# A change to a kernel

A Trainium2 kernel in raw Bass. Each change is traced through the code before it is run; then its result is given, and at the end why.

## The inputs

From the reference program:

~~~python
kernel_name = 'mk_sandwich_d1_jaxref_r8_128839'
_drawn_inputs = setup_inputs
def setup_inputs(seed: int=0):
    np.random.seed(seed)
    _w = jnp.asarray
    def _L0_attn_setup():
        import jax, jax.numpy as jnp
        import numpy as np
        INFTY_APPROX = 1e+30
        ROTARY_BASE = 10000.0
        ATTN_SCALE = 1.0 / 128.0
        def rope(x):
            T, D = (x.shape[-2], x.shape[-1])
            half = D // 2
            pos = jnp.arange(T, dtype=jnp.float32)[:, None]
            freqs = jnp.power(ROTARY_BASE, -jnp.arange(half, dtype=jnp.float32) / half)[None, :]
            rad = pos * freqs
            cos = jnp.cos(rad).astype(x.dtype)
            sin = jnp.sin(rad).astype(x.dtype)
            even, odd = jnp.split(x, 2, axis=-1)
            r_even = even * cos - odd * sin
            r_odd = even * sin + odd * cos
            return jnp.concatenate([r_even, r_odd], axis=-1)
        key = jax.random.key(seed)
        ks = jax.random.split(key, 5)
        B, T, M, H, D = (2, 256, 256, 16, 128)
        stddev = M ** (-0.5)
        return {'x': jax.random.normal(ks[0], (B, T, M), dtype=jnp.float32), 'wq': stddev * jax.random.normal(ks[1], (M, H, D), dtype=jnp.float32), 'wk': stddev * jax.random.normal(ks[2], (M, H, D), dtype=jnp.float32), 'wv': stddev * jax.random.normal(ks[3], (M, H, D), dtype=jnp.float32), 'wo': stddev * jax.random.normal(ks[4], (H, D, M), dtype=jnp.float32)}
    _L0_attn_in = _L0_attn_setup()
    def _L0_ffn_setup():
        import jax, jax.numpy as jnp
        import numpy as np
        ALPHA = 1.702
        LIMIT = 7.0
        TOP_K = 4
        B, S, H = (1, 128, 256)
        E, D = (16, 256)
        key = jax.random.key(seed)
        ks = jax.random.split(key, 7)
        s = 0.02
        return {'hidden_states': jax.random.normal(ks[0], (B, S, H), dtype=jnp.float32), 'router_weight': jax.random.normal(ks[1], (E, H), dtype=jnp.float32) * s, 'router_bias': jax.random.normal(ks[2], (E,), dtype=jnp.float32) * s, 'gate_up_proj': jax.random.normal(ks[3], (E, H, 2 * D), dtype=jnp.float32) * s, 'gate_up_proj_bias': jax.random.normal(ks[4], (E, 2 * D), dtype=jnp.float32) * s, 'down_proj': jax.random.normal(ks[5], (E, D, H), dtype=jnp.float32) * s, 'down_proj_bias': jax.random.normal(ks[6], (E, H), dtype=jnp.float32) * s}
    _L0_ffn_in = _L0_ffn_setup()
    _d = {'L0_attn_x': _L0_attn_in['x'], 'L0_attn_wq': _L0_attn_in['wq'], 'L0_attn_wk': _L0_attn_in['wk'], 'L0_attn_wv': _L0_attn_in['wv'], 'L0_attn_wo': _L0_attn_in['wo'], 'L0_ffn_router_weight': _L0_ffn_in['router_weight'], 'L0_ffn_router_bias': _L0_ffn_in['router_bias'], 'L0_ffn_gate_up_proj': _L0_ffn_in['gate_up_proj'], 'L0_ffn_gate_up_proj_bias': _L0_ffn_in['gate_up_proj_bias'], 'L0_ffn_down_proj': _L0_ffn_in['down_proj'], 'L0_ffn_down_proj_bias': _L0_ffn_in['down_proj_bias']}
    _x0 = _d['L0_attn_x']
    _d['L0_attn_x'] = jax.random.normal(jax.random.fold_in(jax.random.key(seed), 1), (4, 256, 256), dtype=_x0.dtype)
    del _x0
    return _d
def setup_inputs(seed=0):
    import zlib
    import numpy as np
    out = dict(_drawn_inputs(seed))
    spreads = {}
    factors = {}
    for name, (base, spread) in spreads.items():
        noise = np.random.default_rng([zlib.crc32(name.encode()), seed]).standard_normal(out[name].shape)
        drawn = base * np.exp(spread * noise) if base else spread * noise
        out[name] = jnp.asarray(drawn.astype(out[name].dtype))
    for name, factor in factors.items():
        out[name] = (out[name] * factor).astype(out[name].dtype)
    return out
~~~

## The kernel

This version passes the check below. Parts that the changes do not touch are left out, as marked.

~~~python
from contextlib import ExitStack
import numpy as np
import concourse.bass as bass
from concourse import mybir
F32 = mybir.dt.float32
F32R = mybir.dt.float32r
ALU = mybir.AluOpType
ACT = mybir.ActivationFunctionType
AX_X = mybir.AxisListType.X
P = 128
B, T, M = 4, 256, 256
H, D = 16, 128
E, DF, TOP = 16, 256, 4
N = B * T
KM = M // P
TILES = N // P
HALF = N // 2
GROUPS = H // 2
PAIRS = 2 * B
QK_CHUNKS = 8
EPS = 1e-5
NEG = -1e30
ALPHA, LIMIT = 1.702, 7.0
SENTINEL = -3.0e38
FILL = 3.0e38
# ... lines 26 to 29 left out
def block_kernel(nc, x_d, wq_d, wk_d, wv_d, wo_d, rw_d, rb_d, gu_d, gub_d, dn_d, dnb_d,
                 rope_cos_d, rope_sin_d, mask_d, ident_d, out_d):
    ctx = ExitStack()
    with ctx:
        def sb(name, shape, dt=F32):
            return ctx.enter_context(nc.sbuf_tensor(name, shape, dt))
        def sem(name):
            return ctx.enter_context(nc.semaphore(name))
        x = sb("x", [P, TILES, M])
        xn = sb("xn", [P, TILES, M])
        xT_h = sb("xT_h", [P, KM, N], F32R)
        xT_l = sb("xT_l", [P, KM, N], F32R)
        attn = sb("attn", [P, TILES, M])
        moe = sb("moe", [P, TILES, M])
        rope_cos = sb("rope_cos", [P, T])
        rope_sin = sb("rope_sin", [P, T])
        mask = sb("mask", [P, T])
        ident = sb("ident", [P, P])
# ... lines 48 to 79 left out
        gub_rows = sb("gub_rows", [2 * E, 2 * P])
        gate_bias = sb("gate_bias", [P, 2 * E])
        up_bias = sb("up_bias", [P, 2 * E])
        dnb = sb("dnb", [E, M])
        gate = sb("gate", [P, 2, HALF])
        glu = sb("glu", [P, 2, HALF])
        up = sb("up", [P, 2, HALF])
        act = sb("act", [P, 2, HALF])
        actT_h = sb("actT_h", [P, 2, N], F32R)
        actT_l = sb("actT_l", [P, 2, N], F32R)
        rw = sb("rw", [E, M])
        rwT_h = sb("rwT_h", [P, KM, E], F32R)
        rwT_l = sb("rwT_l", [P, KM, E], F32R)
        rb = sb("rb", [P, E])
        logits = sb("logits", [P, TILES, E + 8])
        best = sb("best", [P, TILES, 8])
        top1 = sb("top1", [P, TILES])
        marked = sb("marked", [P, TILES, E + 8])
        chosen = sb("chosen", [P, TILES, E])
        shifted = sb("shifted", [P, TILES, E])
        expo = sb("expo", [P, TILES, E])
        weight = sb("weight", [P, TILES, E])
        wsum = sb("wsum", [P, TILES])
        wrec = sb("wrec", [P, TILES])
        route = sb("route", [P, TILES, E])
        routeT = sb("routeT", [E, N])
        bank = [ctx.enter_context(nc.psum_tensor(f"bank{i}", [P, 512], F32)) for i in range(8)]
        ps_qk = bank[0:2]
        ps_s, ps_pT, ps_oT, ps_v = bank[2:6]
        ps_r = bank[6:8]
# ... lines 110 to 116 stand in the diff
        dma_o = [sem(f"dma_o{a}") for a in range(2)]
        dma_gu = sem("dma_gu")
        dma_dn = sem("dma_dn")
        dma_out = sem("dma_out")
        pool_const = sem("pool_const")
        pool_rstd = sem("pool_rstd")
# ... lines 123 to 126 left out
        pool_gu = [sem(f"pool_gu{r}") for r in range(2)]
        pool_dn = sem("pool_dn")
        pool_act = sem("pool_act")
        act_xT = sem("act_xT")
        act_swap = sem("act_swap")
# ... lines 132 to 140 left out
        act_glu = sem("act_glu")
        act_act = sem("act_act")
        act_small = sem("act_small")
        dve_stat = sem("dve_stat")
        dve_var = sem("dve_var")
        dve_xn = sem("dve_xn")
        dve_x1 = sem("dve_x1")
        dve_xT = sem("dve_xT")
# ... lines 149 to 154 left out
        dve_attn = sem("dve_attn")
        dve_small = sem("dve_small")
        dve_route = sem("dve_route")
        dve_routeT = sem("dve_routeT")
        dve_gate = sem("dve_gate")
        dve_up = sem("dve_up")
        dve_act = sem("dve_act")
        dve_moe = sem("dve_moe")
        dve_out = sem("dve_out")
        pe_xT = sem("pe_xT")
# ... lines 165 to 170 left out
        pe_small = sem("pe_small")
        pe_logits = sem("pe_logits")
        pe_routeT = sem("pe_routeT")
# ... lines 174 to 181 stand in the diff
        wq_cols = wq_d.rearrange("(k p) h d -> h p k d", p=P)
        wk_cols = wk_d.rearrange("(k p) h d -> h p k d", p=P)
        wv_cols = wv_d.rearrange("(k p) (g a) d -> g p k (a d)", p=P, a=2)
        gu_rows = gu_d.rearrange("e (k p) c -> e p k c", p=P)
        dn_rows = dn_d.rearrange("e (k p) m -> e p k m", p=P)
        block = ctx.enter_context(nc.Block())
        @block.sync
        def _(sp):
# ... lines 190 to 196 stand in the diff
            def load_v(g):
                sp.dma_start(raw_v[:, :, :], wv_cols[g]).then_inc(dma_v, 16)
# ... lines 199 to 209 stand in the diff
            sp.dma_start(rb[:, :], rb_d.partition_broadcast(P)).then_inc(dma_small, 16)
            sp.dma_start(gub_rows[:, :], gub_d.rearrange("e (r c) -> (e r) c", r=2)).then_inc(dma_small, 16)
            sp.dma_start(dnb[:, :], dnb_d).then_inc(dma_small, 16)
            with sp.Fori(1, GROUPS) as g:
                sp.wait_ge(pool_qk[0], g)
                load_qk(0, g)
                sp.wait_ge(pool_qk[1], g)
                load_qk(1, g)
                sp.wait_ge(pool_v, g)
                load_v(g)
                sp.wait_ge(pool_o[1], g)
                load_o(1, g)
                sp.wait_ge(pool_o[0], g)
                load_o(0, g)
            sp.dma_start(raw_gu[:, :, :], gu_rows[0]).then_inc(dma_gu, 16)
            sp.dma_start(raw_dn[:, :, :], dn_rows[0]).then_inc(dma_dn, 16)
            with sp.Fori(1, E) as e:
                sp.wait_ge(pool_gu[0], e)
                sp.wait_ge(pool_gu[1], e)
# ... lines 229 to 238 stand in the diff
            pool.memset(attn[:, :, :], 0.0).then_inc(pool_const, 1)
            pool.memset(logits[:, :, E:E + 8], SENTINEL).then_inc(pool_const, 1)
            pool.wait_ge(pool_const, 1)
            def power(n, a, b):
                pool.wait_ge(dve_var, n + 1)
                pool.tensor_tensor(rstd[:, a:b], var_eps[:, a:b], minus_half[:, a:b], ALU.pow).then_inc(pool_rstd, 1)
            def low(out, raw, high, ready, n, done):
                pool.wait_ge(ready, n)
                pool.tensor_tensor(out, raw, high.bitcast(F32), ALU.subtract).then_inc(done, 1)
# ... lines 248 to 271 left out
            for u in range(4):
                power(u, 2 * u, 2 * u + 2)
                if u == 0:
# ... lines 275 to 281 stand in the diff
                    low_v(0)
                if n == 2:
                    low_o(0, 0)
            with pool.Fori(0, GROUPS - 1) as g:
                for p in range(PAIRS):
                    slot(g, p, False)
            for p in range(PAIRS):
                slot(GROUPS - 1, p, True)
            def gu_view(r):
                return raw_gu[:, :, :].rearrange("p k (d s) -> p k s d", s=2)[:, :, :, r * P:(r + 1) * P]
            def low_gu(r, e):
# ... lines 293 to 327 stand in the diff
                return sc.activation(out, in_, ACT.Copy)
            def high_qk(a, g, free=True):
                sc.wait_ge(dma_qk[a], 32 * g + 32)
                if free:
                    sc.wait_ge(pe_qk, QK_CHUNKS * g - 2 + 2 * a)
                copy(qk_h[a][:, :, :, :], raw_qk[a][:, :, :, :]).then_inc(act_qk[a], 1)
            def high_v(g, free=True):
                sc.wait_ge(dma_v, 16 * g + 16)
                if free:
                    sc.wait_ge(pe_v, 4 * g)
                copy(wv_h[:, :, :], raw_v[:, :, :]).then_inc(act_wv, 1)
            def high_o(a, g, free=True):
                sc.wait_ge(dma_o[a], 16 * g + 16)
                if free:
                    sc.wait_ge(pe_r, PAIRS * g - (0 if a else 2))
# ... lines 343 to 369 left out
            def slot(g, p, first, last):
# ... lines 371 to 378 left out
                if p in V_CHUNK and not (last and V_CHUNK[p][0]):
                    dg, b = V_CHUNK[p]
                    free = None if first and not dg else PAIRS * (g + dg - 1) + 4 * (b // 2) + 2 + b % 2 + 1
# ... lines 382 to 413 left out
            with sc.Fori(1, GROUPS - 1) as g:
                for p in range(PAIRS):
                    slot(g, p, False, False)
            for p in range(PAIRS):
                slot(GROUPS - 1, p, False, True)
            oT_high(GROUPS - 1, PAIRS - 1)
            def gu_view(r):
                return raw_gu[:, :, :].rearrange("p k (d s) -> p k s d", s=2)[:, :, :, r * P:(r + 1) * P]
# ... lines 422 to 428 stand in the diff
            def high_dn(e, free=True):
                sc.wait_ge(dma_dn, 16 * e + 16)
# ... lines 431 to 470 stand in the diff
                dve.wait_ge(dve_stat, count["stat"])
            def row_stats(src, tiles):
                for t in tiles:
                    s = dve.bn_stats(stats[:, t, :], src[:, t, :])
                chain(s)
                for t in tiles:
                    s = dve.bn_aggr(mean_var[:, t, :], stats[:, t, :])
                chain(s)
                a, b = tiles[0], tiles[-1] + 1
                dve.tensor_scalar(var_eps[:, a:b], mean_var[:, a:b, 1], EPS, None, ALU.add).then_inc(dve_var, 1)
                count["var"] += 1
                return count["var"]
            def normalise(out, src, t):
                return dve.tensor_scalar(out[:, t, :], src[:, t, :], mean_var[:, t, 0:1], rstd[:, t:t + 1],
                                         ALU.subtract, ALU.mult)
            def xT_low(u, bank_of):
                dve.wait_ge(act_xT, u + 1)
                c = (u % 4) * T
                dve.tensor_tensor(xT_l[:, :, c:c + T], bank_of[:, :].rearrange("p (k t) -> p k t", k=KM),
                                  xT_h[:, :, c:c + T].bitcast(F32), ALU.subtract).then_inc(dve_xT, 1)
# ... lines 491 to 506 left out
            def rotate(n, w, j, free):
                dve.wait_ge(pool_sin, n + 1)
                dve.wait_ge(dve_cos, n + 1)
                if free is not None:
                    dve.wait_ge(pe_s, free)
                dve.tensor_tensor(qkT[:, w, j, :], by_cos[:, w, :], by_sin[:, w, :], ALU.add).then_inc(dve_rope, 1)
            def await_scores(g, p):
                k = PAIRS * g + p
                dve.wait_ge(pe_s, k + 1)
                if not (isinstance(k, int) and k < 2):
                    dve.wait_ge(act_exp, k - 1)
# ... lines 518 to 522 left out
            def normalise_prob(g, p):
                k = PAIRS * g + p
                dve.wait_ge(act_exp, k + 1)
                dve.reciprocal(row_rec[:, p % 2, :], row_sum[:, p % 2, :]).then_inc(dve_rec, 1)
# ... lines 527 to 531 left out
            def oT_low(g, p):
                dve.wait_ge(act_oT, PAIRS * g + p + 1)
                dve.tensor_tensor(oT_l[:, p % 2, :], ps_oT[:, 0:T], oT_h[:, p % 2, :].bitcast(F32),
                                  ALU.subtract).then_inc(dve_oT, 1)
            def add_attn(g, p):
                dve.wait_ge(pe_r, PAIRS * g + p + 1)
                b = pair_batch(p)
# ... lines 539 to 568 stand in the diff
            for p in range(PAIRS):
                slot(0, p, True, False)
# ... lines 571 to 636 stand in the diff
                    if not (isinstance(e, int) and e == 0):
                        dve.wait_ge(dve_moe, 4 * e + 2 * c + w + 1)
                    for s in range(2):
                        t = 4 * c + 2 * w + s
                        m = dve.scalar_tensor_tensor(out=moe[:, t, :], in0=ps_dn[c][w][:, s * M:(s + 1) * M],
# ... lines 642 to 680 stand in the diff
                terms = [t for lh, ll, rh, rl in pairs for t in ((lh, rh), (lh, rl), (ll, rh))]
                for i, (lhs, rhs) in enumerate(terms):
                    m = pe.matmul(out, lhs, rhs, start=first and i == 0, stop=last and i == len(terms) - 1,
                                  skip_group_check=not (first and last))
                return m
            def turn_rows(u, bank_of):
                for s in range(2):
                    for k in range(KM):
                        m = pe.transpose(bank_of[:, k * T + s * P:k * T + (s + 1) * P],
                                         xn[:, 2 * u + s, k * P:(k + 1) * P], ident[:, :])
                m.then_inc(pe_xT, 1)
            def qk_chunk(n, w, a, c, group, free):
                pe.wait_ge(pool_qk[a], group + 1)
                if free:
                    pe.wait_ge(act_swap, n - 1)
                cols = slice(c * HALF, (c + 1) * HALF)
                product(ps_qk[w][:, :], [(qk_h[a][:, w, k, :], qk_l[a][:, w, k, :], xT_h[:, k, cols], xT_l[:, k, cols])
                                         for k in range(KM)]).then_inc(pe_qk, 1)
            def v_chunk(m, b, group, free):
# ... lines 700 to 702 left out
                for s in range(2):
                    cols = slice((2 * b + s) * P, (2 * b + s + 1) * P)
# ... lines 705 to 733 left out
            def output_rows(g, p, first):
# ... lines 735 to 739 left out
                for s in range(2):
                    m = product(ps_r[b % 2][:, s * M:(s + 1) * M],
                                [(oT_h[:, p % 2, s * P:(s + 1) * P], oT_l[:, p % 2, s * P:(s + 1) * P], wo_h[a][:, :], wo_l[a][:, :])],
                                first=(a == 0 and s == 0), last=(a == 1))
                m.then_inc(pe_r, 1)
            def slot(g, p, first, last):
                if not (last and p == PAIRS - 1):
                    scores(g + (p == PAIRS - 1), (p + 1) % PAIRS, True)
                if not (last and p >= 2):
                    unit = (p + 6) // 2
                    qk_chunk(QK_CHUNKS * g + p + 6, p % 2, unit % 2, (unit // 2) % 2, g + (unit >= 4), True)
                turn_prob(g, p, not (first and p == 0))
                if not (first and p == 0):
                    output_rows(g - (p == 0), (p - 1) % PAIRS, first and p != 0)
                if p in V_CHUNK and not (last and V_CHUNK[p][0]):
# ... lines 755 to 761 stand in the diff
            for n in range(6):
                if n == 0:
                    pe.wait_ge(dve_xT, 2)
                if n == 4:
                    pe.wait_ge(dve_xT, 4)
# ... lines 767 to 774 left out
            with pe.Fori(1, GROUPS - 1) as g:
                for p in range(PAIRS):
# ... lines 777 to 807 stand in the diff
                                [(gu_h[r][:, k, w, :], gu_l[r][:, k, w, :], xT_h[:, k, cols], xT_l[:, k, cols])
                                 for k in range(KM)])
                m.then_inc(pe_gu, 1)
            def down(e, c):
                if c == 0:
                    pe.wait_ge(pool_dn, e + 1)
                pe.wait_ge(pool_act, 4 * e + 2 + c + 1)
                for w in range(2):
                    pe.wait_ge(dve_moe, 4 * e + 2 * c + w + 1)
                    for s in range(2):
                        t = 4 * c + 2 * w + s
                        cols = slice(t * P, (t + 1) * P)
                        m = product(ps_dn[c][w][:, s * M:(s + 1) * M],
                                    [(actT_h[:, r, cols], actT_l[:, r, cols], dn_h[:, r, :], dn_l[:, r, :]) for r in range(2)])
# ... lines 822 to 846 stand in the diff
            down(E - 1, 1)
_INS = ["L0_attn_x", "L0_attn_wq", "L0_attn_wk", "L0_attn_wv", "L0_attn_wo", "L0_ffn_router_weight", "L0_ffn_router_bias",
        "L0_ffn_gate_up_proj", "L0_ffn_gate_up_proj_bias", "L0_ffn_down_proj", "L0_ffn_down_proj_bias"]
def _tables():
    half = D // 2
    freqs = np.power(np.float32(10000.0), -np.arange(half, dtype=np.float32) / np.float32(half)).astype(np.float32)
    rad = (freqs[:, None] * np.arange(T, dtype=np.float32)[None, :]).astype(np.float32)
    cos, sin = np.cos(rad).astype(np.float32), np.sin(rad).astype(np.float32)
    mask = np.zeros((P, T), np.float32)
# ... lines 856 to 875 left out
~~~

## The check

Each version is built for the chip and then run in the instruction-level simulator with its race detector on. The run must end, and the outputs must be finite and agree with the reference within bounds. A version can fail by a data race, a semaphore race, a deadlock, NaN or inf, wrong values, a read of memory that it has not written, or a refusal by the build. The simulator fills memory that was never written with NaN and refuses most reads of bytes that still belong to an earlier tile.

## Change 1, to the kernel above

~~~diff
--- before.py
+++ after.py
@@ -110,7 +110,9 @@
         ps_gu = [bank[0:2], bank[2:4]]
         ps_dn = [bank[4:6], bank[6:8]]
         dma_x = [sem(f"dma_x{u}") for u in range(4)]
-        dma_tab = sem("dma_tab")
+        dma_ident = sem("dma_ident")
+        dma_rope = sem("dma_rope")
+        dma_mask = sem("dma_mask")
         dma_small = sem("dma_small")
         dma_qk = [sem(f"dma_qk{a}") for a in range(2)]
         dma_v = sem("dma_v")
@@ -174,8 +176,11 @@
         pe_dnb = sem("pe_dnb")
         pe_gu = sem("pe_gu")
         pe_dn = sem("pe_dn")
-        def wo_slot(p):
-            return 2 * (p // 4) + p % 2
+        def step_rc(e, q):
+            return (q % 2, q // 2) if isinstance(e, int) and e == 0 else (q // 2, q % 2)
+        BETWEEN_EARLY = [("a", 0), ("a", 1), ("b", 0), ("b", 1)]
+        BETWEEN = [("c", 0), ("c", 1), ("a", 2), ("a", 3), ("b", 2), ("b", 3), ("c", 2), ("c", 3)]
+        POWERS = [step for step in BETWEEN_EARLY + BETWEEN if step[0] != "c"]
         V_CHUNK = {1: (0, 2), 2: (0, 3), 5: (1, 0), 6: (1, 1)}
         x_rows = x_d.rearrange("b (s p) m -> p (b s) m", p=P)
         out_rows = out_d.rearrange("b (s p) m -> p (b s) m", p=P)
@@ -190,7 +195,7 @@
             for u in range(4):
                 sp.dma_start(x[:, 2 * u:2 * u + 2, :], x_rows[:, 2 * u:2 * u + 2, :]).then_inc(dma_x[u], 16)
                 if u == 0:
-                    sp.dma_start(ident[:, :], ident_d).then_inc(dma_tab, 16)
+                    sp.dma_start(ident[:, :], ident_d).then_inc(dma_ident, 16)
             def load_qk(a, g):
                 sp.dma_start(raw_qk[a][:, 0, :, :], wq_cols[2 * g + a]).then_inc(dma_qk[a], 16)
                 sp.dma_start(raw_qk[a][:, 1, :, :], wk_cols[2 * g + a]).then_inc(dma_qk[a], 16)
@@ -199,11 +204,11 @@
             def load_o(a, g):
                 sp.dma_start(raw_o[a][:, :], wo_d[2 * g + a]).then_inc(dma_o[a], 16)
             load_qk(0, 0)
-            sp.dma_start(rope_cos[:, :], rope_cos_d).then_inc(dma_tab, 16)
-            sp.dma_start(rope_sin[:, :], rope_sin_d).then_inc(dma_tab, 16)
+            sp.dma_start(rope_cos[:, :], rope_cos_d).then_inc(dma_rope, 16)
+            sp.dma_start(rope_sin[:, :], rope_sin_d).then_inc(dma_rope, 16)
             load_qk(1, 0)
             load_v(0)
-            sp.dma_start(mask[:, :], mask_d).then_inc(dma_tab, 16)
+            sp.dma_start(mask[:, :], mask_d).then_inc(dma_mask, 16)
             load_o(0, 0)
             load_o(1, 0)
             sp.dma_start(rw[:, :], rw_d).then_inc(dma_small, 16)
@@ -229,10 +234,10 @@
                 sp.dma_start(raw_gu[:, :, :], gu_rows[e]).then_inc(dma_gu, 16)
                 sp.wait_ge(pool_dn, e)
                 sp.dma_start(raw_dn[:, :, :], dn_rows[e]).then_inc(dma_dn, 16)
-            for t in range(TILES):
-                sp.wait_ge(dve_out, t + 1)
-                sp.dma_start(out_rows[:, t, :], xn[:, t, :]).then_inc(dma_out, 16)
-            sp.wait_ge(dma_out, 16 * TILES)
+            for u in range(4):
+                sp.wait_ge(dve_out, u + 1)
+                sp.dma_start(out_rows[:, 2 * u:2 * u + 2, :], xn[:, 2 * u:2 * u + 2, :]).then_inc(dma_out, 16)
+            sp.wait_ge(dma_out, 16 * 4)
         @block.gpsimd
         def _(pool):
             pool.memset(minus_half[:, :], -0.5).then_inc(pool_const, 1)
@@ -275,7 +280,7 @@
                     low_qk(0, 0)
                 if u == 1:
                     low_qk(1, 0)
-            pool.wait_ge(dma_tab, 64)
+            pool.wait_ge(dma_rope, 32)
             for n in range(6):
                 times_sine(n, n % 2)
                 if n == 1:
@@ -293,35 +298,36 @@
                 low(gu_l[r][:, :, :, :], gu_view(r), gu_h[r][:, :, :, :], act_gu[r], e + 1, pool_gu[r])
             def low_dn(e):
                 low(dn_l[:, :, :], raw_dn[:, :, :], dn_h[:, :, :], act_dn, e + 1, pool_dn)
-            low_gu(0, 0)
-            low_gu(1, 0)
+            for i, (_, u) in enumerate(POWERS):
+                power(4 + i, 2 * u, 2 * u + 2)
+                if i == len(BETWEEN_EARLY) - 1:
+                    low_gu(0, 0)
+                    low_gu(1, 0)
             low_dn(0)
-            for t in range(TILES):
-                power(4 + 2 * t, t, t + 1)
-                power(5 + 2 * t, t, t + 1)
             def low_act(e, q):
-                s = 4 * e + q
-                r, c = q // 2, q % 2
-                pool.wait_ge(act_act, s + 1)
+                r, c = step_rc(e, q)
+                pool.wait_ge(act_act, 4 * e + q + 1)
                 pool.tensor_tensor(actT_l[:, r, c * HALF:(c + 1) * HALF], act[:, q % 2, :],
                                    actT_h[:, r, c * HALF:(c + 1) * HALF].bitcast(F32),
                                    ALU.subtract).then_inc(pool_act, 1)
-            def expert(e, first, last):
-                for q in range(4):
-                    if q == 1 and not first:
-                        low_gu(1, e)
-                    if q == 3:
-                        if not first:
-                            low_dn(e)
-                        if not last:
-                            low_gu(0, e + 1)
-                    low_act(e, q)
-            expert(0, True, False)
+            def expert(e, last):
+                low_gu(1, e)
+                if not last:
+                    low_gu(0, e + 1)
+                low_act(e, 0)
+                low_act(e, 1)
+                low_dn(e)
+                low_act(e, 2)
+                low_act(e, 3)
+            for q in range(4):
+                low_act(0, q)
+                if q == 2:
+                    low_gu(0, 1)
             with pool.Fori(1, E - 1) as e:
-                expert(e, False, False)
-            expert(E - 1, False, True)
-            for t in range(TILES):
-                power(4 + 2 * TILES + t, t, t + 1)
+                expert(e, False)
+            expert(E - 1, True)
+            for u in range(4):
+                power(4 + len(POWERS) + u, 2 * u, 2 * u + 2)
         @block.scalar
         def _(sc):
             def copy(out, in_):
@@ -422,7 +428,7 @@
             def high_gu(r, e, free=True):
                 sc.wait_ge(dma_gu, 16 * e + 16)
                 if free:
-                    sc.wait_ge(pe_gu, 4 * e - 2 + 2 * r)
+                    sc.wait_ge(pe_gu, 3 if isinstance(e, int) and e == 1 and r == 0 else 4 * e - 2 + 2 * r)
                 for k in range(KM):
                     c = copy(gu_h[r][:, k, :, :], gu_view(r)[:, k, :, :])
                 c.then_inc(act_gu[r], 1)
@@ -431,40 +437,60 @@
                 if free:
                     sc.wait_ge(pe_dn, 4 * e)
                 copy(dn_h[:, :, :], raw_dn[:, :, :]).then_inc(act_dn, 1)
+            def xT_high_2(u, bank_of):
+                sc.wait_ge(pe_xT, 4 + u + 1)
+                copy(xT_h[:, :, u * T:(u + 1) * T], bank_of[:, :].rearrange("p (k t) -> p k t", k=KM)).then_inc(act_xT, 1)
+            def gelu(e, q, first):
+                s = 4 * e + q
+                sc.wait_ge(dve_gate, s + 1)
+                if not (first and q < 2):
+                    sc.wait_ge(dve_act, s - 1)
+                sc.activation(glu[:, q % 2, :], gate[:, q % 2, :], ACT.Gelu_apprx_sigmoid).then_inc(act_glu, 1)
+            def act_high(e, q, first):
+                s = 4 * e + q
+                r, c = step_rc(e, q)
+                sc.wait_ge(dve_act, s + 1)
+                if not first:
+                    sc.wait_ge(pe_dn, 4 * (e - 1) + 2 * c + 2)
+                copy(actT_h[:, r, c * HALF:(c + 1) * HALF], act[:, q % 2, :]).then_inc(act_act, 1)
+            def expert(e, last):
+                high_gu(1, e)
+                gelu(e, 0, False)
+                gelu(e, 1, False)
+                if not last:
+                    high_gu(0, e + 1)
+                act_high(e, 0, False)
+                gelu(e, 2, False)
+                act_high(e, 1, False)
+                high_dn(e)
+                act_high(e, 2, False)
+                gelu(e, 3, False)
+                act_high(e, 3, False)
             high_gu(0, 0, False)
             high_gu(1, 0, False)
             high_dn(0, False)
-            for u in range(4):
-                xT_high2 = sc.wait_ge(pe_xT, 4 + u + 1)
-                copy(xT_h[:, :, u * T:(u + 1) * T], bank[u][:, :].rearrange("p (k t) -> p k t", k=KM)).then_inc(act_xT, 1)
+            xT_high_2(0, bank[0])
+            xT_high_2(1, bank[1])
+            gelu(0, 0, True)
+            act_high(0, 0, True)
+            gelu(0, 1, True)
+            act_high(0, 1, True)
+            xT_high_2(2, bank[4])
+            xT_high_2(3, bank[5])
             sc.wait_ge(dve_small, 8)
             sc.activation(expo[:, :, :], shifted[:, :, :], ACT.Exp).then_inc(act_small, 1)
-            def expert(e, first, last):
-                for q in range(4):
-                    s = 4 * e + q
-                    r, c = q // 2, q % 2
-                    sc.wait_ge(dve_gate, s + 1)
-                    if not (first and q < 2):
-                        sc.wait_ge(dve_act, s - 1)
-                    sc.activation(glu[:, q % 2, :], gate[:, q % 2, :], ACT.Gelu_apprx_sigmoid).then_inc(act_glu, 1)
-                    if q == 1 and not first:
-                        high_gu(1, e)
-                    if q == 3:
-                        if not first:
-                            high_dn(e)
-                        if not last:
-                            high_gu(0, e + 1)
-                    sc.wait_ge(dve_act, s + 1)
-                    if not first:
-                        sc.wait_ge(pe_dn, 4 * (e - 1) + 2 * c + 2)
-                    copy(actT_h[:, r, c * HALF:(c + 1) * HALF], act[:, q % 2, :]).then_inc(act_act, 1)
-            expert(0, True, False)
+            gelu(0, 2, True)
+            act_high(0, 2, True)
+            gelu(0, 3, True)
+            high_gu(0, 1)
+            act_high(0, 3, True)
             with sc.Fori(1, E - 1) as e:
-                expert(e, False, False)
-            expert(E - 1, False, True)
+                expert(e, False)
+            expert(E - 1, True)
         @block.vector
         def _(dve):
             count = {"stat": 0, "var": 0}
+            var_at = {}
             def chain(ins):
                 count["stat"] += 1
                 ins.then_inc(dve_stat, 1)
@@ -539,30 +565,31 @@
                 v = attn[:, 2 * b:2 * b + 2, :]
                 dve.tensor_tensor(v, ps_r[b % 2][:, :].rearrange("p (s m) -> p s m", s=2), v, ALU.add).then_inc(dve_attn, 1)
             def slot(g, p, first, last):
+                if not (last and p == PAIRS - 1):
+                    await_scores(g + (p == PAIRS - 1), (p + 1) % PAIRS)
                 if not (first and p == 0):
                     oT_low(g - (p == 0), (p - 1) % PAIRS)
-                if not (last and p == PAIRS - 1):
-                    await_scores(g + (p == PAIRS - 1), (p + 1) % PAIRS)
-                if not (last and p >= 3):
-                    n = QK_CHUNKS * g + p + 5
-                    j = ((p + 5) // 2) % 4
-                    free = None if first and (p + 5) // 2 < 4 else PAIRS * g + 2 * ((p + 5) // 2) - 6
-                    rotate(n, (p + 1) % 2, j, free)
                 if not (last and p == PAIRS - 1):
                     row_max((p + 1) % PAIRS)
                 if not (last and p >= 2):
                     cosine(QK_CHUNKS * g + p + 6, p % 2)
                 if not (last and p == PAIRS - 1):
                     normalise_prob(g + (p == PAIRS - 1), (p + 1) % PAIRS)
+                if not (last and p >= 3):
+                    n = QK_CHUNKS * g + p + 5
+                    j = ((p + 5) // 2) % 4
+                    free = None if first and (p + 5) // 2 < 4 else PAIRS * g + 2 * ((p + 5) // 2) - 6
+                    rotate(n, (p + 1) % 2, j, free)
                 if not (first and p < 2) and pair_head((p - 2) % PAIRS):
                     add_attn(g - (p < 2), (p - 2) % PAIRS)
             for n in range(6):
                 if n == 0:
-                    dve.wait_ge(dma_tab, 64)
+                    dve.wait_ge(dma_rope, 32)
                 cosine(n, n % 2)
                 if n >= 1:
                     rotate(n - 1, (n - 1) % 2, (n - 1) // 2, None)
             await_scores(0, 0)
+            dve.wait_ge(dma_mask, 16)
             row_max(0)
             normalise_prob(0, 0)
             dve.wait_ge(pool_const, 3)
@@ -571,66 +598,90 @@
             with dve.Fori(1, GROUPS - 1) as g:
                 for p in range(PAIRS):
                     slot(g, p, False, False)
+            def between(kind, u):
+                tiles = [2 * u, 2 * u + 1]
+                if kind == "a":
+                    dve.wait_ge(dve_attn, 4 * (GROUPS - 1) + u + 1)
+                    var_at["a", u] = row_stats(attn, tiles)
+                if kind == "b":
+                    dve.wait_ge(pool_rstd, var_at["a", u])
+                    for t in tiles:
+                        m = normalise(attn, attn, t)
+                    chain(m)
+                    v = x[:, 2 * u:2 * u + 2, :]
+                    chain(dve.tensor_tensor(v, attn[:, 2 * u:2 * u + 2, :], v, ALU.add))
+                    var_at["b", u] = row_stats(x, tiles)
+                if kind == "c":
+                    dve.wait_ge(pool_rstd, var_at["b", u])
+                    for t in tiles:
+                        m = normalise(xn, x, t)
+                    m.then_inc(dve_xn, 1)
+            def small_tables():
+                dve.wait_ge(pe_small, 1)
+                dve.tensor_copy(gate_bias[:, :], bank[0][:, 0:2 * E])
+                dve.tensor_scalar(up_bias[:, :], bank[0][:, 2 * E:4 * E], 1.0, None, ALU.add)
+                dve.tensor_copy(rwT_h[:, :, :], bank[0][:, 4 * E:6 * E].rearrange("p (k e) -> p k e", k=KM)).then_inc(dve_small, 1)
+                dve.wait_ge(dve_small, 1)
+                dve.tensor_tensor(rwT_l[:, :, :], bank[0][:, 4 * E:6 * E].rearrange("p (k e) -> p k e", k=KM),
+                                  rwT_h[:, :, :].bitcast(F32), ALU.subtract).then_inc(dve_small, 1)
             for p in range(PAIRS):
                 slot(GROUPS - 1, p, False, True)
+                if p == 3:
+                    small_tables()
+                if p == 5:
+                    for kind, u in BETWEEN_EARLY[:2]:
+                        between(kind, u)
+                if p == 6:
+                    for kind, u in BETWEEN_EARLY[2:]:
+                        between(kind, u)
             oT_low(GROUPS - 1, PAIRS - 1)
+            for kind, u in BETWEEN[:2]:
+                between(kind, u)
             add_attn(GROUPS - 1, PAIRS - 2)
             add_attn(GROUPS - 1, PAIRS - 1)
-            dve.wait_ge(dve_attn, 4 * GROUPS)
-            dve.wait_ge(pe_small, 1)
-            dve.tensor_copy(gate_bias[:, :], bank[0][:, 0:2 * E])
-            dve.tensor_scalar(up_bias[:, :], bank[0][:, 2 * E:4 * E], 1.0, None, ALU.add)
-            dve.tensor_copy(rwT_h[:, :, :], bank[0][:, 4 * E:6 * E].rearrange("p (k e) -> p k e", k=KM)).then_inc(dve_small, 1)
-            dve.wait_ge(dve_small, 1)
-            dve.tensor_tensor(rwT_l[:, :, :], bank[0][:, 4 * E:6 * E].rearrange("p (k e) -> p k e", k=KM),
-                              rwT_h[:, :, :].bitcast(F32), ALU.subtract).then_inc(dve_small, 1)
-            for t in range(TILES):
-                n = row_stats(attn, [t])
-                dve.wait_ge(pool_rstd, n)
-                chain(normalise(attn, attn, t))
-                dve.tensor_tensor(x[:, t, :], attn[:, t, :], x[:, t, :], ALU.add).then_inc(dve_x1, 1)
-                dve.wait_ge(dve_x1, t + 1)
-                n = row_stats(x, [t])
-                dve.wait_ge(pool_rstd, n)
-                normalise(xn, x, t).then_inc(dve_xn, 1)
-                if t % 2 == 1 and t > 1:
-                    xT_low(4 + t // 2 - 1, bank[t // 2 - 1])
-            xT_low(7, bank[3])
-            dve.wait_ge(pe_logits, 1)
-            dve.wait_ge(dma_small, 64)
-            dve.tensor_tensor(logits[:, :, 0:E], bank[4][:, 0:TILES * E].rearrange("p (t e) -> p t e", e=E),
-                              rb[:, :].unsqueeze(1).broadcast_to([P, TILES, E]), ALU.add).then_inc(dve_small, 1)
-            dve.wait_ge(dve_small, 3)
-            for t in range(TILES):
-                m = dve.max(best[:, t, :], logits[:, t, 0:E])
-            m.then_inc(dve_small, 1)
-            dve.wait_ge(dve_small, 4)
-            dve.memset(best[:, :, TOP:8], SENTINEL).then_inc(dve_small, 1)
-            dve.wait_ge(dve_small, 5)
-            for t in range(TILES):
-                m = dve.match_replace(marked[:, t, :], best[:, t, :], logits[:, t, :], FILL)
-            m.then_inc(dve_small, 1)
-            dve.wait_ge(dve_small, 6)
-            dve.tensor_tensor(chosen[:, :, :], marked[:, :, 0:E], logits[:, :, 0:E], ALU.not_equal).then_inc(dve_small, 1)
-            dve.tensor_tensor(shifted[:, :, :], logits[:, :, 0:E], best[:, :, 0:1].broadcast_to([P, TILES, E]),
-                              ALU.subtract).then_inc(dve_small, 1)
-            dve.wait_ge(act_small, 1)
-            dve.wait_ge(dve_small, 8)
-            dve.tensor_tensor(weight[:, :, :], expo[:, :, :], chosen[:, :, :], ALU.mult).then_inc(dve_small, 1)
-            dve.wait_ge(dve_small, 9)
-            dve.tensor_reduce(wsum[:, :], weight[:, :, :], AX_X, ALU.add).then_inc(dve_small, 1)
-            dve.wait_ge(dve_small, 10)
-            dve.reciprocal(wrec[:, :], wsum[:, :]).then_inc(dve_small, 1)
-            dve.wait_ge(dve_small, 11)
-            dve.tensor_tensor(route[:, :, :], weight[:, :, :], wrec[:, :].unsqueeze(2).broadcast_to([P, TILES, E]),
-                              ALU.mult).then_inc(dve_route, 1)
-            for c in range(2):
-                dve.wait_ge(pe_routeT, c + 1)
-                dve.tensor_copy(routeT[:, c * HALF:(c + 1) * HALF], bank[4 + c][0:E, :]).then_inc(dve_routeT, 1)
-            for u in range(4):
-                dve.wait_ge(pe_dnb, u + 1)
-                dve.tensor_copy(moe[:, 2 * u:2 * u + 2, :], bank[4 + u][:, :].rearrange("p (s m) -> p s m", s=2)).then_inc(dve_moe, 1)
-            dve.wait_ge(dve_moe, 4)
+            for kind, u in BETWEEN[2:4]:
+                between(kind, u)
+            xT_low(4, bank[0])
+            xT_low(5, bank[1])
+            for kind, u in BETWEEN[4:]:
+                between(kind, u)
+            def router():
+                dve.wait_ge(pe_logits, 1)
+                dve.wait_ge(dma_small, 64)
+                dve.tensor_tensor(logits[:, :, 0:E], bank[6][:, 0:TILES * E].rearrange("p (t e) -> p t e", e=E),
+                                  rb[:, :].unsqueeze(1).broadcast_to([P, TILES, E]), ALU.add).then_inc(dve_small, 1)
+                dve.wait_ge(dve_small, 3)
+                for t in range(TILES):
+                    m = dve.max(best[:, t, :], logits[:, t, 0:E])
+                m.then_inc(dve_small, 1)
+                dve.wait_ge(dve_small, 4)
+                dve.memset(best[:, :, TOP:8], SENTINEL).then_inc(dve_small, 1)
+                dve.wait_ge(dve_small, 5)
+                for t in range(TILES):
+                    m = dve.match_replace(marked[:, t, :], best[:, t, :], logits[:, t, :], FILL)
+                m.then_inc(dve_small, 1)
+                dve.wait_ge(dve_small, 6)
+                dve.tensor_tensor(chosen[:, :, :], marked[:, :, 0:E], logits[:, :, 0:E], ALU.not_equal).then_inc(dve_small, 1)
+                dve.tensor_tensor(shifted[:, :, :], logits[:, :, 0:E], best[:, :, 0:1].broadcast_to([P, TILES, E]),
+                                  ALU.subtract).then_inc(dve_small, 1)
+                dve.wait_ge(act_small, 1)
+                dve.wait_ge(dve_small, 8)
+                dve.tensor_tensor(weight[:, :, :], expo[:, :, :], chosen[:, :, :], ALU.mult).then_inc(dve_small, 1)
+                dve.wait_ge(dve_small, 9)
+                dve.tensor_reduce(wsum[:, :], weight[:, :, :], AX_X, ALU.add).then_inc(dve_small, 1)
+                dve.wait_ge(dve_small, 10)
+                dve.reciprocal(wrec[:, :], wsum[:, :]).then_inc(dve_small, 1)
+                dve.wait_ge(dve_small, 11)
+                dve.tensor_tensor(route[:, :, :], weight[:, :, :], wrec[:, :].unsqueeze(2).broadcast_to([P, TILES, E]),
+                                  ALU.mult).then_inc(dve_route, 1)
+            def router_part_2():
+                for c in range(2):
+                    dve.wait_ge(pe_routeT, c + 1)
+                    dve.tensor_copy(routeT[:, c * HALF:(c + 1) * HALF], bank[4 + c][0:E, :]).then_inc(dve_routeT, 1)
+                for u in range(4):
+                    dve.wait_ge(pe_dnb, u + 1)
+                    dve.tensor_copy(moe[:, 2 * u:2 * u + 2, :], bank[4 + u][:, :].rearrange("p (s m) -> p s m", s=2)).then_inc(dve_moe, 1)
+                dve.wait_ge(dve_moe, 4)
             def add_moe(e, c):
                 for w in range(2):
                     dve.wait_ge(pe_dn, 4 * e + 2 * c + w + 1)
@@ -642,39 +693,63 @@
                                                      scalar=route[:, t, bass.ds(e, 1)], in1=moe[:, t, :],
                                                      op0=ALU.mult, op1=ALU.add)
                     m.then_inc(dve_moe, 1)
-            def expert(e, first, last):
+            def clamp(e, q, first):
+                s = 4 * e + q
+                r, _ = step_rc(e, q)
+                dve.wait_ge(pe_gu, s + 1)
+                if not (first and q < 2):
+                    dve.wait_ge(act_glu, s - 1)
+                dve.tensor_scalar(gate[:, q % 2, :], ps_gu[q % 2][0][:, :], gate_bias[:, bass.ds(2 * e + r, 1)], LIMIT,
+                                  ALU.add, ALU.min).then_inc(dve_gate, 1)
+                if not (first and q < 2):
+                    dve.wait_ge(dve_act, s - 1)
+                dve.tensor_scalar(up[:, q % 2, :], ps_gu[q % 2][1][:, :], up_bias[:, bass.ds(2 * e + r, 1)], 1.0 - LIMIT,
+                                  ALU.add, ALU.max).then_inc(dve_up, 1)
+            def gated(e, q, first):
+                s = 4 * e + q
+                dve.wait_ge(act_glu, s + 1)
+                dve.wait_ge(dve_up, s + 1)
+                if not (first and q < 2):
+                    dve.wait_ge(pool_act, s - 1)
+                dve.scalar_tensor_tensor(out=act[:, q % 2, :], in0=up[:, q % 2, :], scalar=1.0 + LIMIT,
+                                         in1=glu[:, q % 2, :], op0=ALU.min, op1=ALU.mult).then_inc(dve_act, 1)
+            def expert(e, first):
                 for q in range(4):
-                    s = 4 * e + q
-                    r = q // 2
-                    dve.wait_ge(pe_gu, s + 1)
-                    if not (first and q < 2):
-                        dve.wait_ge(act_glu, s - 1)
-                    dve.tensor_scalar(gate[:, q % 2, :], ps_gu[q % 2][0][:, :], gate_bias[:, bass.ds(2 * e + r, 1)], LIMIT,
-                                      ALU.add, ALU.min).then_inc(dve_gate, 1)
-                    if not (first and q < 2):
-                        dve.wait_ge(dve_act, s - 1)
-                    dve.tensor_scalar(up[:, q % 2, :], ps_gu[q % 2][1][:, :], up_bias[:, bass.ds(2 * e + r, 1)], 1.0 - LIMIT,
-                                      ALU.add, ALU.max).then_inc(dve_up, 1)
-                    if q < 2 and not first:
-                        add_moe(e - 1, q)
-                    dve.wait_ge(act_glu, s + 1)
-                    dve.wait_ge(dve_up, s + 1)
-                    if not (first and q < 2):
-                        dve.wait_ge(pool_act, s - 1)
-                    dve.scalar_tensor_tensor(out=act[:, q % 2, :], in0=up[:, q % 2, :], scalar=1.0 + LIMIT,
-                                             in1=glu[:, q % 2, :], op0=ALU.min, op1=ALU.mult).then_inc(dve_act, 1)
-            expert(0, True, False)
-            with dve.Fori(1, E - 1) as e:
-                expert(e, False, False)
-            expert(E - 1, False, True)
-            add_moe(E - 1, 0)
-            add_moe(E - 1, 1)
-            dve.wait_ge(dve_moe, 4 + 4 * E)
-            for t in range(TILES):
-                n = row_stats(moe, [t])
-                dve.wait_ge(pool_rstd, n)
-                chain(normalise(moe, moe, t))
-                dve.tensor_tensor(xn[:, t, :], moe[:, t, :], x[:, t, :], ALU.add).then_inc(dve_out, 1)
+                    clamp(e, q, first)
+                    gated(e, q, first)
+                    if q in (1, 2) and not first:
+                        add_moe(e - 1, q - 1)
+            for q in range(4):
+                clamp(0, q, True)
+                gated(0, q, True)
+                if q == 1:
+                    xT_low(6, bank[4])
+                    xT_low(7, bank[5])
+                    router()
+            clamp(1, 0, False)
+            gated(1, 0, False)
+            router_part_2()
+            for q in range(1, 4):
+                clamp(1, q, False)
+                gated(1, q, False)
+                if q < 3:
+                    add_moe(0, q - 1)
+            with dve.Fori(2, E) as e:
+                expert(e, False)
+            def finish(u):
+                dve.wait_ge(pool_rstd, var_at["out", u])
+                for t in (2 * u, 2 * u + 1):
+                    m = normalise(moe, moe, t)
+                chain(m)
+                dve.tensor_tensor(xn[:, 2 * u:2 * u + 2, :], moe[:, 2 * u:2 * u + 2, :], x[:, 2 * u:2 * u + 2, :],
+                                  ALU.add).then_inc(dve_out, 1)
+            for c in range(2):
+                add_moe(E - 1, c)
+                for u in (2 * c, 2 * c + 1):
+                    dve.wait_ge(dve_moe, 4 * E + u + 1)
+                    var_at["out", u] = row_stats(moe, [2 * u, 2 * u + 1])
+                for u in (2 * c, 2 * c + 1):
+                    finish(u)
         @block.tensor
         def _(pe):
             def product(out, pairs, first=True, last=True):
@@ -755,7 +830,7 @@
                     dg, b = V_CHUNK[p]
                     v_chunk(4 * (g + dg) + b, b, g + dg, True)
                 weigh_values(g, p, not (first and p == 0))
-            pe.wait_ge(dma_tab, 64)
+            pe.wait_ge(dma_ident, 16)
             for u in range(4):
                 pe.wait_ge(dve_xn, u + 1)
                 turn_rows(u, bank[2 + u])
@@ -777,31 +852,21 @@
                     slot(g, p, False, False)
             for p in range(PAIRS):
                 slot(GROUPS - 1, p, False, True)
+                if p == 2:
+                    pe.wait_ge(act_swap, QK_CHUNKS * GROUPS)
+                    pe.wait_ge(dma_small, 64)
+                    for s in range(2):
+                        rows = gub_rows[:, :].rearrange("q (d s) -> q s d", s=2)[:, s, :]
+                        pe.transpose(bank[0][:, s * 2 * E:(s + 1) * 2 * E], rows, ident[0:2 * E, 0:2 * E])
+                    for k in range(KM):
+                        m = pe.transpose(bank[0][:, (4 + k) * E:(5 + k) * E], rw[:, k * P:(k + 1) * P], ident[0:E, 0:E])
+                    m.then_inc(pe_small, 1)
             output_rows(GROUPS - 1, PAIRS - 1, False)
-            pe.wait_ge(dma_small, 64)
-            for s in range(2):
-                rows = gub_rows[:, :].rearrange("q (d s) -> q s d", s=2)[:, s, :]
-                pe.transpose(bank[0][:, s * 2 * E:(s + 1) * 2 * E], rows, ident[0:2 * E, 0:2 * E])
-            for k in range(KM):
-                m = pe.transpose(bank[0][:, (4 + k) * E:(5 + k) * E], rw[:, k * P:(k + 1) * P], ident[0:E, 0:E])
-            m.then_inc(pe_small, 1)
-            pe.wait_ge(dve_small, 2)
-            for u in range(4):
-                pe.wait_ge(dve_xn, 4 + 2 * u + 2)
-                turn_rows(u, bank[u])
-            pe.wait_ge(dve_xT, 8)
-            for t in range(TILES):
-                cols = slice(t * P, (t + 1) * P)
-                m = product(bank[4][:, t * E:(t + 1) * E],
-                            [(xT_h[:, k, cols], xT_l[:, k, cols], rwT_h[:, k, :], rwT_l[:, k, :]) for k in range(KM)])
-            m.then_inc(pe_logits, 1)
             def gate_up(e, q, free):
-                s = 4 * e + q
-                r, c = q // 2, q % 2
-                if c == 0:
-                    pe.wait_ge(pool_gu[r], e + 1)
-                if free:
-                    pe.wait_ge(dve_up, s - 1)
+                r, c = step_rc(e, q)
+                pe.wait_ge(pool_gu[r], e + 1)
+                if free:
+                    pe.wait_ge(dve_up, 4 * e + q - 1)
                 cols = slice(c * HALF, (c + 1) * HALF)
                 for w in range(2):
                     m = product(ps_gu[q % 2][w][:, :],
@@ -822,25 +887,45 @@
                     m.then_inc(pe_dn, 1)
             def expert(e, first, last):
                 for q in range(4):
-                    if q < 2 and not first:
-                        down(e - 1, q)
                     gate_up(e, q, not (first and q < 2))
+                    if q in (1, 2) and not first:
+                        down(e - 1, q - 1)
+            pe.wait_ge(dve_small, 2)
+            for u in range(2):
+                pe.wait_ge(dve_xn, 4 + u + 1)
+                turn_rows(u, bank[u])
+            pe.wait_ge(dve_xT, 6)
             gate_up(0, 0, False)
+            gate_up(0, 1, False)
+            for u in range(2, 4):
+                pe.wait_ge(dve_xn, 4 + u + 1)
+                turn_rows(u, bank[2 + u])
+            pe.wait_ge(dve_xT, 8)
+            for t in range(TILES):
+                cols = slice(t * P, (t + 1) * P)
+                m = product(bank[6][:, t * E:(t + 1) * E],
+                            [(xT_h[:, k, cols], xT_l[:, k, cols], rwT_h[:, k, :], rwT_l[:, k, :]) for k in range(KM)])
+            m.then_inc(pe_logits, 1)
+            gate_up(0, 2, True)
+            gate_up(0, 3, True)
             pe.wait_ge(dve_route, 1)
             for t in range(TILES):
                 m = pe.transpose(bank[4 + t // 4][0:E, (t % 4) * P:(t % 4 + 1) * P], route[:, t, :], ident[:, :])
                 if t % 4 == 3:
                     m.then_inc(pe_routeT, 1)
-            gate_up(0, 1, False)
+            gate_up(1, 0, True)
             pe.wait_ge(dve_routeT, 2)
             for t in range(TILES):
                 m = pe.matmul(bank[4 + t // 2][:, (t % 2) * M:(t % 2 + 1) * M], routeT[:, t * P:(t + 1) * P], dnb[:, :],
                               start=True, stop=True)
                 if t % 2 == 1:
                     m.then_inc(pe_dnb, 1)
-            gate_up(0, 2, True)
-            gate_up(0, 3, True)
-            with pe.Fori(1, E - 1) as e:
+            gate_up(1, 1, True)
+            down(0, 0)
+            gate_up(1, 2, True)
+            down(0, 1)
+            gate_up(1, 3, True)
+            with pe.Fori(2, E - 1) as e:
                 expert(e, False, False)
             expert(E - 1, False, True)
             down(E - 1, 0)
~~~

### Trace

1. Hunks in order.
   - `dma_tab` splits into `dma_ident`, `dma_rope`, `dma_mask`.
   - `wo_slot` goes. `step_rc`, `BETWEEN_EARLY`, `BETWEEN`, `POWERS` arrive.
   - Output DMA goes by two tiles, `dma_out` 64.
   - Pool: powers by unit, `low_gu`/`low_dn`/`low_act` reordered.
   - ACT: special wait 3 in `high_gu`, new expert order, `xT_high_2` on banks 0, 1, 4, 5.
   - DVE: `slot` reordered, `between`, `small_tables`, `router`, `clamp`/`gated`, loop `Fori(2, E)`, `finish`.
   - PE: small transposes into bank 0 after slot 2 of the last group, logits in bank 6, expert 0 and 1 unrolled, `down` moved after `gate_up`.

2. Table DMAs. `dma_rope` gets two increments of 16, and Pool and DVE wait for 32. `dma_ident` and `dma_mask` have one DMA each and are waited at 16, before the transposes and before `row_max(0)`. By the Trainium skill's DMA page only the full count proves landing, and every wait here is a full count. Whether omitted lines still name `dma_tab` or `wo_slot` is not visible; the printed PE code indexes `wo_h[a]` directly.

3. DVE `slot`. Does `await_scores` before `oT_low` close a cycle? PE slot p issues `scores(p+1)` before `output_rows(p-1)`, so the score does not need this `oT_low`. PE slot p-1 needs `oT_low(p-2)`, given one DVE slot earlier. Rotate now follows `cosine(8g+p+6)`: the chunks p+6 and p+5 use opposite `by_cos` halves, and the earlier user, chunk p+4, was rotated in slot p-1. At even p rotate finishes unit p/2+2, first used by pair p+4, whose scores PE issues in slot p+3. No cycle. The prologue has the same cosine-then-rotate order.

4. Small transposes at p == 2. Bank 0 is `ps_qk[0]`, whose last chunk is 56+0+6 = 62; chunk 63 uses bank 1. `pe.wait_ge(act_swap, QK_CHUNKS * GROUPS)` asks for 64, so both swaps are over. Could ACT reach swap 63 only after scores(4), which PE now issues later? DVE rotates chunk 63 in slot 2, before `row_max(4)` in slot 3. That rotate waits `pool_sin`, which is fed by the swap, so swap 63 cannot depend on exp of pair 4. The bodies of swap and cosine are left out; regular `qk_chunk` frees the bank with `act_swap` alone at the same distance. DVE reads bank 0 after its slot 3, and `pe.wait_ge(dve_small, 2)` stands before `turn_rows(0, bank[0])`.

5. Rstd counts. Initial stats leave `dve_var` at 4. DVE makes a0, a1, b0, b1, a2, a3, b2, b3 = 5 to 12. `POWERS` filters "c" out and gives the same order, with `power(4+i)` waiting 5+i. The out powers are `power(12+u)`, waiting 13+u, matching `var_at["out", u]` = 13 to 16.
   Overwrite of `rstd` or `mean_var`? In "b" the normalise is chained before the new stats, and its new power waits on those stats. The "c" readers precede the out stats on DVE by all the experts. `var_eps` for b is written after `pool_rstd` of a.

6. Is attn complete at "a"? Heads sit at pairs 2, 3, 6, 7, consistent with four increments a group and the old total 32. Slots 4 and 5 of group 7 bring `dve_attn` to 29 and 30; a0 waits 29, a1 waits 30. Then `add_attn` of pairs 6 and 7 gives 31 and 32 before a2, a3.

7. Pool blocking. DVE stops in b0 after slot 6 for `pool_rstd` 5, while Pool may be in its own slot 7. DVE's slot 7 holds only `oT_low(7,6)`. Pool's slot body is left out, but its printed duties are sine and low weights, and DVE has already normalised pair 7 in slot 6. Powers 4 to 7 come before `low_gu(0, 0)`, so b0, b1, c0, c1 never wait for ACT's `high_gu`. Powers 8 and on wait for ACT's `high_gu`, which needs only oT_high(7,7) and DMAs; PE supplies that before DVE's next blocking wait.

8. Second transpose. c0, c1 raise `dve_xn` to 5, 6. PE writes banks 0, 1; ACT copies (act_xT 5, 6); DVE `xT_low(4)`, `(5)` give `dve_xT` 6. `gate_up(0,0)` then writes banks 0, 1, and `gate_up(0,1)` banks 2, 3, behind the finished probability work of pair 7. For e = 0 `step_rc` gives (0,0), (1,0), (0,1), (1,1): the first two read only columns 0:512, exactly units 0 and 1. Units 2, 3 go to banks 4, 5; bank 4 was last read by `oT_low(7,7)`, awaited in `output_rows`. `dve_xT` 8 precedes logits into bank 6, and follows `add_attn(7,6)` in DVE's FIFO.

9. Router order. ACT: gelu and act_high for q 0 and 1, then xT 2, 3, then Exp. DVE: clamp/gated 0, 1, then xT_low 6, 7, router. PE: gate_up 0, 1, turn rows, logits, gate_up 2, 3 waiting `dve_up` 1, 2. These agree. `dve_small` runs 1, 2 (tables), 3, 4, 5, 6, 7, 8, then 9, 10, 11. Route transposes enter banks 4, 5 after `dve_route`, behind xT_low 6, 7. `gate_up(1,0)` needs `pool_gu[0]` 2: ACT's `high_gu(0,1)` after gelu(0,3), waiting `pe_gu` 3, the second and last use of r = 0 in expert 0. Pool reaches it after `low_act(0,2)`. DVE does clamp/gated(1,0) and then `router_part_2`; PE does gate_up(1,0) and then dnb matmuls, so neither blocks the other.

10. Middle expert, e = 5.
    - ACT `high_gu(1,5)` waits `pe_gu` 20; gelu 0, 1; `high_gu(0,6)` waits `pe_gu` 22 and `dma_gu` 112.
    - Sync issues that DMA after both `pool_gu` reach 6, which `low_gu(1,5)` gives.
    - `act_high(5,0)` waits `pe_dn` 18: PE's `down(4,0)` follows gate_up(5,1), with `pool_act` 19 and `dve_moe` from expert 3.
    - `gated(5,2)` waits `pool_act` 21, low_act(5,0), whose act_high comes before gelu(5,2).
    - `act_high(5,1)` waits `pe_dn` 20 from `down(4,1)`, issued after gate_up(5,2).
    - DVE clamp(5,2) comes after add_moe(4,0), whose matmuls precede gate_up(5,2).
    
    No cycle. `gate`, `up`, `glu`, `act` halves all keep the distance s-1.

11. Expert 0 into `down`: `down(0,0)` waits `pool_act` 3 and c = 0 is complete at 2; `down(0,1)` waits 4. `down(0,*)` also waits `dve_moe` 2c+w+1, the copy out of the same bank. `act_high(1,0)` waits `pe_dn` 2, which frees c = 0 for both r.

12. End. DVE runs add_moe(14) in e = 15, then add_moe(15,c). `dve_moe` reaches 64+u+1, and the stats wait `4 * E + u + 1`. Finish writes `xn` for two tiles, one `dve_out` each; sync waits 1 to 4, and the last wait is 64. Each normalise here is chained before its reader; by the skill's VectorE page the DRAIN does not make a same-engine read after a write safe.

13. Weighing. No printed wait is short, no count is off and no cycle appears. The riskiest new access is the PE transpose into bank 0 during the last group, closed by `pe.wait_ge(act_swap, QK_CHUNKS * GROUPS)` and, on the reading side, `dve_small` 2. Residual risk lies in omitted slot bodies. The forecast is that the version passes.

Verdict before the run: it passes the check (chance of passing: 86 in 100).

### Result

The version passed the check.

## Why change 1 passed

A near version deadlocked:

~~~text
DeadlockException: Deadlock detected!
simulate(): machine quiescent with 29 timeline(s) still parked — deadlock:
  core 0 I-122: parked on SemWait { wait: SyncWait { sync_type: semaphore, id: 124, ant_name: Some("pool_gu0"), wait_mode: sem_ge_reg, wait_value: None, wait_reg: Some("SP_SP___fori_116_i_snap_119") }, receive_overhead_ns: 0 }
  core 0 I-1517: parked on SemWait { wait: SyncWait { sync_type: semaphore, id: 117, ant_name: Some("pool_rstd"), wait_mode: sem_ge_imm, wait_value: Some(5), wait_reg: None }, receive_overhead_ns: 7 }
[cut]
~~~

From that version to this one:

~~~diff
--- before.py
+++ after.py
@@ -299,8 +299,8 @@
             def low_dn(e):
                 low(dn_l[:, :, :], raw_dn[:, :, :], dn_h[:, :, :], act_dn, e + 1, pool_dn)
-            low_gu(0, 0)
             for i, (_, u) in enumerate(POWERS):
                 power(4 + i, 2 * u, 2 * u + 2)
-                if i == 3:
+                if i == len(BETWEEN_EARLY) - 1:
+                    low_gu(0, 0)
                     low_gu(1, 0)
             low_dn(0)
~~~

The tightest place is Pool's order between its last attention slot and the second norm. DVE now blocks after slot 6 of the last group, in `between("b", 0)`, on `dve.wait_ge(pool_rstd, var_at["a", u])`, value 5, before it issues `oT_low(7,6)` in slot 7. PE's slot 7 issues `output_rows(7,6)`, which needs that `oT_low` (its wait is left out, so likely), ahead of `weigh_values(7,7)`. ACT runs `oT_high(GROUPS - 1, PAIRS - 1)` before `high_gu(0, 0, False)`.

Pool must therefore issue the a0 and a1 powers, which b0 and b1 wait for ahead of slot 7, before anything that waits on `act_gu`. The passing loop does so, and with two powers to spare: `if i == len(BETWEEN_EARLY) - 1:` puts `low_gu(0, 0)` after `power(4)` to `power(7)`.

The near version ran `low_gu(0, 0)` first. Pool then waited for `act_gu[0]`, ACT for pair 7's output, PE for DVE's slot 7, and DVE for Pool. The message shows I-1517 parked on `pool_rstd` at 5, the a0 power, and SP parked on `pool_gu0`. The Pool, ACT and PE waits are cut from it. The rule comes from the code: each engine's program order plus its waits must form no cycle.

On a chip. No chip run of this version is shown, and a pass in the simulator leaves that open.

The trace in hindsight. The forecast was right. Step 7 decided it: powers 4 to 7 before `low_gu(0, 0)`. Step 7 is false in "PE supplies that before DVE's next blocking wait": DVE must first pass the wait in `oT_low(7,6)`, since PE issues `weigh_values(7,7)` after `output_rows(7,6)`, and DVE's wait for `act_oT` 64 in `oT_low(7,7)` is itself met only by that `oT_high(7,7)`. The chain still ends, because slot 7 comes before DVE's next `pool_rstd` wait. Step 13 ranked the bank 0 transposes as riskiest; the near run points to step 7's order. Steps 2, 4, 7 and 8 leaned on left-out lines; for the simulator, the pass settles the doubts about leftover `dma_tab` or `wo_slot` names and about the hidden slot bodies.

To carry over. When work that waits on another engine is moved into the tail of a software pipeline, follow each new wait through every engine's program order, and check that the engine serving it is not first held by work behind the waiter.
